# A change to a kernel

A Trainium2 kernel in Tile. Each change is traced through the code before it is run; then its result is given, and at the end why.

## The inputs

From the reference program:

~~~python
kernel_name = 'mk_recurrent_d1_jaxref_r8_b64d6f'
~~~

The reference program's inputs, by name, type and shape:

~~~text
L0_attn_hidden_states: float32 [4, 512, 256]
L0_attn_W_qkv: float32 [256, 8192]
L0_attn_W_z: float32 [256, 4096]
L0_attn_W_b: float32 [256, 32]
L0_attn_W_a: float32 [256, 32]
L0_attn_conv_w: float32 [8192, 4]
L0_attn_dt_bias: float32 [32]
L0_attn_A_log: float32 [32]
L0_attn_norm_w: float32 [128]
L0_attn_W_out: float32 [4096, 256]
L0_ffn_W_router: float32 [8, 256]
L0_ffn_W_sgate: float32 [1, 256]
L0_ffn_Ws_gate_up: float32 [256, 1408]
L0_ffn_Ws_down: float32 [704, 256]
L0_ffn_We_gate_up: float32 [8, 256, 352]
L0_ffn_We_down: float32 [8, 176, 256]
~~~

## The kernel

This version passes the check below. Parts that the changes do not touch are left out, as marked.

~~~python
# ... lines 1 to 3 stand in the diff
from concourse import mybir
from concourse.masks import make_identity, make_lower_triangular, make_upper_triangular
from concourse._compat import with_exitstack
F32 = mybir.dt.float32
AF = mybir.ActivationFunctionType
ALU = mybir.AluOpType
AX = mybir.AxisListType
PSUM = bass.MemoryType.PSUM
P = 128
B, T, D = 4, 512, 256
NT = B * T // P
TB = T // P
KT = D // P
NK, NV = 16, 32
REP = NV // NK
DH = 128
CONV = 4
E, I_MOE, I_SH = 8, 176, 704
NS = 2 * NV + E + 1
M = REP * TB
Q = P // 32
PITCH = 32 * P + 32
LAG = 7
# ... lines 27 to 30 left out
def col(ap, m):
    return ap.unsqueeze(2).to_broadcast([ap.shape[0], ap.shape[1], m])
@with_exitstack
def gated_delta_ffn_kernel(
    ctx: ExitStack,
    tc: tile.TileContext,
    x, w_qkv, w_z, w_b, w_a, conv_w, dt_bias, a_log, norm_w, w_out,
    w_router, w_sgate, ws_gate_up, ws_down, we_gate_up, we_down,
    out,
):
    nc = tc.nc
    x_t = x.flatten_outer_dims().rearrange("(t p) d -> p t d", p=P)
    out_t = out.flatten_outer_dims().rearrange("(t p) d -> p t d", p=P)
# ... lines 44 to 57 stand in the diff
    def mm3(out_, lh, ll, rh, rl, start, stop):
        nc.tensor.matmul(out_, lhsT=lh, rhs=rh, start=start, stop=False)
        nc.tensor.matmul(out_, lhsT=lh, rhs=rl, start=False, stop=False)
        nc.tensor.matmul(out_, lhsT=ll, rhs=rh, start=False, stop=stop)
    ident4 = const.tile([P, TB, P], F32, name="ident4")
    for c in range(TB):
        make_identity(nc, ident4[:, c, :])
    ident = ident4[:, 0, :]
    xh = const.tile([P, KT, NT * P], F32R, name="xh")
    xl = const.tile([P, KT, NT * P], F32R, name="xl")
    acc = const.tile([P, NT, D], F32, name="acc")
    cw = const.tile([P, 64, CONV], F32, name="cw")
    nw = const.tile([P, 1], F32, name="nw")
    neg_eg = const.tile([P, NT, NV], F32, name="neg_eg")
    eg_rest = const.tile([P, NT, NV], F32, name="eg_rest")
    eg_all = const.tile([P, NT, NV], F32, name="eg_all")
# ... lines 74 to 76 left out
    nc.gpsimd.memset(mhalf, -0.5)
    xts = [const.tile([P, M, P], F32, name=f"xt{i}") for i in range(2)]
    tfs = [const.tile([P, M, 64], F32, name=f"tf{i}") for i in range(2)]
    for a in (*xts, *tfs):
        nc.gpsimd.memset(a, 0.0)
    NR = 3 * NV + E + 1
# ... lines 83 to 88 stand in the diff
        slow = pre.tile([P, P], F32, name="slow")
        make_lower_triangular(nc, slow, 1.0, diag=False)
        ones = pre.tile([P, P], F32, name="ones")
        nc.gpsimd.memset(ones, 1.0)
        before = pre.tile([P, E, E], F32, name="before")
        nc.gpsimd.memset(before, 1.0)
        nc.gpsimd.affine_select(
            out=before, in_=before, pattern=[[1, E], [-1, E]], compare_op=ALU.is_gt,
            fill=0.0, base=0, channel_multiplier=0,
# ... lines 98 to 101 left out
        rs_rows = pre.tile([E + 1, D], F32, name="rs_rows")
        dtb = pre.tile([P, NV], F32, name="dtb")
        ea = pre.tile([P, NV], F32, name="ea")
        xbs = []
        for b in range(B):
            xb = pre.tile([P, TB, D], F32, name=f"xb{b}")
            nc.sync.dma_start(out=xb, in_=x_t[:, b * TB : (b + 1) * TB, :])
            xbs.append(xb)
        nc.scalar.dma_start(out=wsm[:, :, 0:NV], in_=w_b.rearrange("(k p) n -> p k n", p=P))
        nc.scalar.dma_start(out=wsm[:, :, NV : 2 * NV], in_=w_a.rearrange("(k p) n -> p k n", p=P))
        nc.scalar.dma_start(out=rs_rows[0:E, :], in_=w_router)
        nc.scalar.dma_start(out=rs_rows[E : E + 1, :], in_=w_sgate)
        nc.scalar.dma_start(out=dtb, in_=dt_bias.partition_broadcast(P))
# ... lines 115 to 121 stand in the diff
            wsm[:, :, 2 * NV : NS], pt[:, 0 : KT * 16].rearrange("p (k n) -> p k n", k=KT)[:, :, 0 : E + 1]
        )
        sm = pre.tile([P, NT, NS], F32, name="sm")
        for b in range(B):
            xb = xbs[b]
            st = pre2.tile([P, TB, 6], F32, name="st")
            mv = pre2.tile([P, TB, 2], F32, name="mv")
            for t in range(TB):
                nc.vector.bn_stats(st[:, t, :], xb[:, t, :])
                nc.vector.bn_aggr(mv[:, t, :], st[:, t, :])
# ... lines 132 to 134 left out
            nc.vector.reciprocal(rstd, sd)
            xn = pre2.tile([P, TB, D], F32, name="xn")
            for t in range(TB):
                nc.vector.tensor_scalar(
                    xn[:, t, :], xb[:, t, :], mv[:, t, 0:1], rstd[:, t : t + 1], ALU.subtract, ALU.mult
# ... lines 140 to 152 stand in the diff
                        pt[:, t * P : t * P + NS], lhsT=xnT[:, k, t * P : (t + 1) * P], rhs=wsm[:, k, :],
                        start=(k == 0), stop=(k == KT - 1),
                    )
            nc.vector.tensor_copy(
                sm[:, b * TB : (b + 1) * TB, :], pt.rearrange("p (t n) -> p t n", t=TB)[:, :, 0:NS]
            )
        cols = pre.tile([P, NT, NR], F32, name="cols")
        nc.scalar.activation(cols[:, :, 0:NV], sm[:, :, 0:NV], AF.Sigmoid)
        nc.scalar.activation(cols[:, :, NR - 1], sm[:, :, NS - 1], AF.Sigmoid)
        nc.scalar.activation(ea, ea, AF.Exp)
        av = pre.tile([P, NT, NV], F32, name="av")
        nc.vector.tensor_tensor(av, sm[:, :, NV : 2 * NV], bc(dtb, NT), ALU.add)
        sp = pre.tile([P, NT, NV], F32, name="sp")
        nc.scalar.activation(sp, av, AF.Abs)
        nc.scalar.activation(sp, sp, AF.Exp, scale=-1.0)
        s1 = pre.tile([P, NT, NV], F32, name="s1")
        nc.vector.tensor_scalar(s1, sp, 2.0, None, ALU.add)
        nc.vector.reciprocal(s1, s1)
        nc.vector.tensor_tensor(s1, s1, sp, ALU.mult)
        s2 = pre.tile([P, NT, NV], F32, name="s2")
        nc.vector.tensor_tensor(s2, s1, s1, ALU.mult)
        nc.vector.tensor_scalar(sp, s2, 1.0 / 17.0, None, ALU.mult)
        for n in (15, 13, 11, 9, 7, 5, 3):
            nc.vector.scalar_tensor_tensor(sp, sp, 1.0 / n, s2, ALU.add, ALU.mult)
        nc.vector.scalar_tensor_tensor(sp, sp, 1.0, s1, ALU.add, ALU.mult)
        nc.vector.tensor_scalar(av, av, 0.0, None, ALU.max)
        nc.vector.scalar_tensor_tensor(sp, sp, 2.0, av, ALU.mult, ALU.add)
        g = pre.tile([P, NT, NV], F32, name="g")
        nc.vector.scalar_tensor_tensor(g, sp, -1.0, bc(ea, NT), ALU.mult, ALU.mult)
        nc.vector.tensor_scalar(g, g, -256.0, None, ALU.max)
        nc.scalar.activation(cols[:, :, NV : 2 * NV], g, AF.Exp)
# ... lines 184 to 190 stand in the diff
        lg = sm[:, :, 2 * NV : 2 * NV + E]
        mx = pre.tile([P, NT], F32, name="mx")
        nc.vector.tensor_reduce(mx, lg, AX.X, ALU.max)
        pr = pre.tile([P, NT, E], F32, name="pr")
        nc.vector.tensor_tensor(pr, lg, col(mx, E), ALU.subtract)
        nc.scalar.activation(pr, pr, AF.Exp)
        nc.vector.tensor_reduce(mx, pr, AX.X, ALU.add)
        nc.vector.reciprocal(mx, mx)
        nc.vector.tensor_tensor(pr, pr, col(mx, E), ALU.mult)
        rank = pre.tile([P, NT, E], F32, name="rank")
        for t in range(NT):
            mine, other = col(pr[:, t, :], E), bc(pr[:, t, :], E)
            tie = pre2.tile([P, E, E], F32, name="tie")
            nc.vector.tensor_tensor(tie, other, mine, ALU.is_equal)
            nc.vector.tensor_tensor(tie, tie, before, ALU.mult)
            gt = pre2.tile([P, E, E], F32, name="gt")
            nc.vector.tensor_tensor(gt, other, mine, ALU.is_gt)
            nc.vector.tensor_tensor(gt, gt, tie, ALU.add)
            nc.vector.tensor_reduce(rank[:, t, :], gt, AX.X, ALU.add)
# ... lines 210 to 216 stand in the diff
        nc.vector.memset(rows[NV : 2 * NV, :, 0], 0.0)
        nc.sync.dma_start(out=rows_d, in_=rows.rearrange("p t n -> p (t n)"))
        for r in range(REP):
            nc.sync.dma_start(
                out=beta_d[:, :, r, :], in_=rows_d[r:NV:REP, :].rearrange("j (b t) -> j b t", b=B)
            )
    k_d = ctx.enter_context(tc.tile_pool(name="k_d", bufs=LAG + 4, space=DRAM))
    inv_d = ctx.enter_context(tc.tile_pool(name="inv_d", bufs=3, space=DRAM))
    wk_p = ctx.enter_context(tc.tile_pool(name="wk_p", bufs=2))
    kp = ctx.enter_context(tc.tile_pool(name="kp", bufs=2))
    sub = ctx.enter_context(tc.tile_pool(name="sub", bufs=1))
    def load(pool, src, n, name):
        raw = kp.tile([P, KT, n], F32, name="raw", tag="raw")
        nc.sync.dma_start(out=raw, in_=src.rearrange("(k p) n -> p k n", p=P))
        hi = pool.tile([P, KT, n], F32R, name=f"{name}h")
        lo = pool.tile([P, KT, n], F32R, name=f"{name}l")
        split(raw, hi, lo)
# ... lines 234 to 240 stand in the diff
                start=(k == 0), stop=(k == KT - 1),
            )
        nc.scalar.activation(dst, pm, AF.Copy, scale=cw[:, ct, CONV - 1 : CONV])
        for d in range(1, CONV):
            w_ = CONV - 1 - d
            nc.vector.scalar_tensor_tensor(
                dst[:, d:], pm[:, : T - d], cw[:, ct, w_ : w_ + 1], dst[:, d:], ALU.mult, ALU.add
            )
        nc.scalar.activation(dst, dst, AF.Silu)
    spilled, groups = {}, {}
    def keys(j, b):
        if b == 0:
            groups[j] = dict(
                wk=load(wk_p, w_qkv[:, (NK + j) * DH : (NK + j + 1) * DH], DH, "wk"),
                lb=sub.tile([P, 32, 32], F32, name="lb"),
            )
            groups[j]["beta"] = sub.tile([P, 32], F32, name="bb")
            nc.sync.dma_start(
                out=groups[j]["beta"], in_=beta_d[j].rearrange("b r (p t) -> (b r p) t", t=32)
            )
        gr = groups[j]
        abs_ = []
        for r in range(REP):
            a = kp.tile([P, T], F32, name="ab")
            nc.sync.dma_start(
                out=a, in_=rows_d[NV + REP * j + r, b * T : (b + 1) * T].partition_broadcast(P)
            )
            abs_.append(a)
# ... lines 269 to 274 stand in the diff
            nc.tensor.matmul(pk[:, cs], lhsT=kT[:, cs], rhs=kT[:, cs], start=True, stop=True)
        at = kp.tile([P, REP, T], F32, name="at")
        for r in range(REP):
            nc.vector.tensor_tensor_scan(
                ke[:, 1 + r, :], abs_[r], ident4.rearrange("p c t -> p (c t)"), 0.0, ALU.mult, ALU.add
            )
            nc.vector.tensor_tensor(at[:, r, :], pk, ke[:, 1 + r, :], ALU.mult)
        at_d = k_d.tile([M * Q * PITCH], F32, name="at_d")
        whole = at_d.rearrange("(m y) -> m y", m=M)[:, : P * P].rearrange("m (i t) -> i m t", i=P)
        nc.sync.dma_start(out=whole, in_=at.rearrange("p r (c t) -> p (r c) t", c=TB))
        ke_d = k_d.tile([P, (1 + REP) * T], F32, name="ke_d")
        nc.sync.dma_start(out=ke_d, in_=ke.rearrange("p n t -> p (n t)"))
        diag = at_d.rearrange("(p y) -> p y", y=PITCH)[:, : 32 * P].rearrange("p (i t) -> p i t", i=32)
# ... lines 288 to 293 stand in the diff
        w = sub.tile([P, 32, 32], F32, name="w")
        nn = sub.tile([P, 32], F32, name="nn")
        wd = w.rearrange("p t a -> p (t a)")[:, 0 : 32 * 32 : 33]
        ld = lb.rearrange("p i t -> p (i t)")[:, 0 : 32 * 32 : 33]
        nc.gpsimd.memset(w, 0.0)
        nc.vector.tensor_scalar(nn, ld, 1e-6, None, ALU.add)
        n_d = inv_d.tile([P, 32], F32, name="n_d")
        nc.sync.dma_start(out=n_d, in_=nn)
        rn = sub.tile([P, 32], F32, name="rn")
        nc.vector.reciprocal(rn, nn)
        cb = sub.tile([P, 32], F32, name="cb")
        nc.vector.tensor_tensor(cb, rn, beta, ALU.mult)
        nc.vector.tensor_copy(wd, cb)
        nc.gpsimd.tensor_tensor(lb, lb, bc(cb, 32), ALU.mult)
        n_r = sub.tile([B * M, P], F32, name="n_r")
        nc.sync.dma_start(out=n_r, in_=n_d.rearrange("(m q) t -> m (q t)", q=Q))
        pt = mm_bank()
        nc.tensor.transpose(pt[:, : B * M], n_r, ident[: B * M, : B * M])
        rk = wk_p.tile([P, B, TB], F32, name="rk")
        nc.vector.tensor_copy(rk, pt[:, : B * M].rearrange("p (b r c) -> p b r c", b=B, r=REP)[:, :, 0, :])
        nc.gpsimd.tensor_tensor(
            rk.rearrange("p b c -> p (b c)"), rk.rearrange("p b c -> p (b c)"), half, ALU.pow
        )
        gr["rk"] = rk
        yield
        for i in range(31):
            nt, na = 31 - i, i + 1
            tmp = sub.tile([P, 256], F32, name="tmp", bufs=2)
            tv = tmp[:, : nt * na].rearrange("p (t a) -> p t a", t=nt)
            nc.gpsimd.tensor_tensor(tv, col(lb[:, i, i + 1 :], na), bc(w[:, i, :na], nt), ALU.mult)
            nc.gpsimd.tensor_tensor(w[:, i + 1 :, :na], w[:, i + 1 :, :na], tv, ALU.subtract)
            yield
        w_d = inv_d.tile([P, 32 * 32], F32, name="w_d")
        nc.sync.dma_start(out=w_d, in_=w.rearrange("p t a -> p (t a)"))
        w2 = sub.tile([P, 32, 32], F32, name="w2")
        nc.vector.tensor_copy(w2, w.rearrange("p t a -> p a t"))
        w2_d = inv_d.tile([P, 32 * 32], F32, name="w2_d")
# ... lines 331 to 336 stand in the diff
        with tc.tile_pool(name="ff", bufs=1) as ff, tc.tile_pool(name="ff2", bufs=2) as ff2:
            we = ff.tile([P, KT, 2, E * I_MOE], F32, name="we")
            ws = ff.tile([P, KT, 2, I_SH], F32, name="ws")
            wdn = ff.tile([P, len(tiles), D], F32, name="wdn")
            for k in range(KT):
                for u in range(2):
                    nc.sync.dma_start(
# ... lines 344 to 365 stand in the diff
                    ul = ff2.tile([P, KT, 2, P], F32R, name="ul")
                    split(raw, uh[:, :, :, :m], ul[:, :, :, :m])
                    dh = ff2.tile([P, D], F32R, name="dh")
                    dl = ff2.tile([P, D], F32R, name="dl")
                    split(wdn[:m, n, :], dh[:m, :], dl[:m, :])
                    cb = ff2.tile([P, 2, T], F32, name="cbr")
                    if n < NE:
                        p0 = 0
                        while p0 < m:
                            e = (c0 + p0) // I_MOE
                            p1 = min(m, (e + 1) * I_MOE - c0)
                            row = rows_d[3 * NV + e, b0 * T : (b0 + 2) * T]
                            nc.sync.dma_start(
                                out=cb[p0:p1, :, :].rearrange("p b t -> p (b t)"), in_=row.partition_broadcast(p1 - p0)
                            )
                            p0 = p1
                    else:
                        row = rows_d[NR - 1, b0 * T : (b0 + 2) * T]
                        nc.sync.dma_start(
                            out=cb[:m, :, :].rearrange("p b t -> p (b t)"), in_=row.partition_broadcast(m)
# ... lines 386 to 392 stand in the diff
                                    p_[:m, :], uh[:, k, u, :m], ul[:, k, u, :m], xh[:, k, tok], xl[:, k, tok],
                                    start=(k == 0), stop=(k == KT - 1),
                                )
                        sg = ff2.tile([P, T], F32, name="sg")
                        nc.scalar.activation(sg[:m, :], pg[:m, :], AF.Silu)
                        nc.gpsimd.tensor_tensor(sg[:m, :], sg[:m, :], cb[:m, i, :], ALU.mult)
                        h = ff2.tile([P, T], F32, name="h")
                        nc.vector.tensor_tensor(h[:m, :], pu[:m, :], sg[:m, :], ALU.mult)
# ... lines 401 to 434 stand in the diff
        v0 = (2 * NK + REP * j) * DH
        gr["wv"] = load(wts, w_qkv[:, v0 : v0 + REP * DH], REP * DH, "wv")
        gr["wz"] = load(wts, w_z[:, j * REP * DH : (j + 1) * REP * DH], REP * DH, "wz")
        raw = kp.tile([P, REP, D], F32, name="raw", tag="raw")
        nc.sync.dma_start(
            out=raw, in_=w_out[j * REP * DH : (j + 1) * REP * DH, :].rearrange("(r p) d -> p r d", p=P)
        )
# ... lines 442 to 460 stand in the diff
            for m in range(M):
# ... lines 462 to 552 stand in the diff
                    mm3(
                        pz[:, t * 256 : (t + 1) * 256], xh[:, k, tok], xl[:, k, tok], gr["wz"][0][:, k, :],
# ... lines 555 to 566 stand in the diff
            tt = t0 + c
# ... lines 568 to 587 stand in the diff
                for r in range(REP):
                    nc.tensor.matmul(
                        pu[:, r * DH : (r + 1) * DH], lhsT=v["kte"][:, r, c, :], rhs=y[:, r, :], start=True, stop=True
# ... lines 591 to 597 stand in the diff
                            sn[:, r, :], st[:, r, :], eg_all[:, tt, h : h + 1], pu[:, r * DH : (r + 1) * DH],
                            ALU.mult, ALU.add,
                        )
            po = o_bank()
            if st is not None:
                for r in range(REP):
                    nc.tensor.matmul(
                        po[:, r * DH : (r + 1) * DH], lhsT=v["qe"][:, r, (c - 1) * P : c * P], rhs=st[:, r, :],
                        start=(r == 0), stop=False,
                    )
            for r in range(REP):
                nc.tensor.matmul(
                    po[:, r * DH : (r + 1) * DH], lhsT=ke[:, 1 + r, cs], rhs=y[:, r, :],
                    start=(st is None and r == 0), stop=(r == REP - 1),
                )
            st = sn
# ... lines 614 to 678 stand in the diff
    "L0_ffn_Ws_gate_up", "L0_ffn_Ws_down", "L0_ffn_We_gate_up", "L0_ffn_We_down",
]
_OUTS = [((B, T, D), "float32")]
def kernel(**inputs):
    import numpy as _np
    import concourse.bacc as _bacc
    from concourse.bass_utils import run_bass_kernel_spmd as _run
    nc = _bacc.Bacc("TRN2", target_bir_lowering=False, num_devices=1)
    arrays, args = {}, []
    for name in _INS:
        a = _np.ascontiguousarray(inputs[name])
        arrays[f"in_{name}_dram"] = a
        args.append(nc.dram_tensor(f"in_{name}_dram", a.shape, mybir.dt.from_np(a.dtype), kind="ExternalInput").ap())
    for i, (shape, dtype) in enumerate(_OUTS):
        dt = mybir.dt.from_np(_np.dtype(dtype))
        args.append(nc.dram_tensor(f"out_{i}_dram", shape, dt, kind="ExternalOutput").ap())
# ... lines 695 to 698 left out
~~~

## The check

Each version is built for the chip and then run in the instruction-level simulator with its race detector on. The run must end, and the outputs must be finite and agree with the reference within bounds. A version can fail by a data race, a semaphore race, a deadlock, NaN or inf, wrong values, a read of memory that it has not written, or a refusal by the build. The simulator fills memory that was never written with NaN and refuses most reads of bytes that still belong to an earlier tile. Tile gives a tile its slot at its first write; tiles of one tag take their slots in the order in which the code first writes them, while other ready work may be reordered; a deadlock over slots is found when the kernel is built.

## Change 1, to the kernel above

~~~diff
--- before.py
+++ after.py
@@ -1,3 +1,4 @@
+from collections import deque
 from contextlib import ExitStack
 import concourse.bass as bass
 import concourse.tile as tile
@@ -44,14 +45,12 @@
     const = ctx.enter_context(tc.tile_pool(name="const", bufs=1))
     ps = ctx.enter_context(tc.tile_pool(name="ps", bufs=2, space=PSUM))
     dram = ctx.enter_context(tc.tile_pool(name="dram", bufs=1, space=DRAM))
-    def bank(tag, bufs):
-        return ps.tile([P, 512], F32, tag=tag, bufs=bufs, name=f"ps_{tag}")
+    def bank(pool, tag, bufs):
+        return pool.tile([P, 512], F32, tag=tag, bufs=bufs, name=f"ps_{tag}")
+    def pj_bank():
+        return bank(ps, "pj", 2)
     def mm_bank():
-        return bank("mm", 4)
-    def rec_bank():
-        return bank("rec", 2)
-    def o_bank():
-        return bank("o", 2)
+        return bank(ps, "mm", 2)
     def split(src, hi, lo):
         nc.scalar.copy(hi, src)
         nc.vector.tensor_tensor(lo, src, hi.bitcast(F32), ALU.subtract)
@@ -83,6 +82,10 @@
     rows_d = dram.tile([NR, NT * P], F32, name="rows_d")
     beta_d = dram.tile([NK, B, REP, T], F32, name="beta_d")
     gate_d = dram.tile([B, P, TB, D], F32, name="gate_d")
+    phase = ExitStack()
+    ps4 = phase.enter_context(tc.tile_pool(name="ps4", bufs=4, space=PSUM))
+    def big_bank():
+        return bank(ps4, "big", 4)
     with tc.tile_pool(name="pre", bufs=1) as pre, tc.tile_pool(name="pre2", bufs=2) as pre2:
         upper = pre.tile([P, P], F32, name="upper")
         make_upper_triangular(nc, upper, 1.0, diag=True)
@@ -115,7 +118,7 @@
         nc.scalar.dma_start(out=ea, in_=a_log.partition_broadcast(P))
         nc.scalar.dma_start(out=nw, in_=norm_w.unsqueeze(1))
         nc.scalar.dma_start(out=cw, in_=conv_w.rearrange("(c p) w -> p c w", p=P))
-        pt = mm_bank()
+        pt = big_bank()
         for k in range(KT):
             nc.tensor.transpose(pt[:, k * 16 : k * 16 + E + 1], rs_rows[:, k * P : (k + 1) * P], ident[: E + 1, : E + 1])
         nc.vector.tensor_copy(
@@ -140,13 +143,13 @@
                 )
             xnT = pre2.tile([P, KT, T], F32, name="xnT")
             for k in range(KT):
-                pt = mm_bank()
+                pt = big_bank()
                 for t in range(TB):
                     nc.tensor.transpose(pt[:, t * P : (t + 1) * P], xn[:, t, k * P : (k + 1) * P], ident)
                 nc.scalar.copy(xnT[:, k, :], pt)
                 tok = slice(b * T, (b + 1) * T)
                 split(pt, xh[:, k, tok], xl[:, k, tok])
-            pt = mm_bank()
+            pt = big_bank()
             for t in range(TB):
                 for k in range(KT):
                     nc.tensor.matmul(
@@ -184,7 +187,7 @@
         gf = g.rearrange("p t h -> p (t h)")
         eg = cols[:, :, 2 * NV : 3 * NV]
         for lhs, dst in ((upper, eg), (slow, eg_rest), (ones, eg_all)):
-            pt = mm_bank()
+            pt = big_bank()
             nc.tensor.matmul(pt, lhsT=lhs, rhs=gf, start=True, stop=True)
             nc.scalar.activation(dst, pt.rearrange("p (t h) -> p t h", t=NT), AF.Exp)
         nc.vector.tensor_scalar(neg_eg, eg, -1.0, None, ALU.mult)
@@ -210,7 +213,7 @@
         nc.vector.scalar_tensor_tensor(cols[:, :, 3 * NV : 3 * NV + E], rank, 2.0, pr, ALU.is_lt, ALU.mult)
         rows = pre.tile([NR, NT, P], F32, name="rows")
         for b in range(B):
-            pt = mm_bank()
+            pt = big_bank()
             for t in range(TB):
                 nc.tensor.transpose(pt[:NR, t * P : (t + 1) * P], cols[:, b * TB + t, :], ident)
             nc.scalar.copy(rows[:, b * TB : (b + 1) * TB, :], pt[:NR, :].rearrange("p (t n) -> p t n", t=TB))
@@ -234,7 +237,7 @@
         return hi, lo
     def channels(w, cols_, ct, b, dst):
         tok = slice(b * T, (b + 1) * T)
-        pm = mm_bank()
+        pm = pj_bank()
         for k in range(KT):
             mm3(
                 pm, w[0][:, k, cols_], w[1][:, k, cols_], xh[:, k, tok], xl[:, k, tok],
@@ -269,6 +272,7 @@
         ke = kp.tile([P, 1 + REP, T], F32, name="ke")
         kT = ke[:, 0, :]
         channels(gr["wk"], slice(0, DH), NK + j, b, kT)
+        yield
         pk = mm_bank()
         for c in range(TB):
             cs = slice(c * P, (c + 1) * P)
@@ -288,6 +292,9 @@
         n = M * Q
         nc.sync.dma_start(out=gr["lb"][b * n : (b + 1) * n, :, :], in_=diag[:, :, 0:32])
         spilled[j, b] = dict(at=whole, ke=ke_d)
+        if b == B - 1:
+            pending.append(substitute(j))
+        yield
     def substitute(j):
         gr = groups[j]
         lb, beta = gr["lb"], gr["beta"]
@@ -331,6 +338,11 @@
         nc.sync.dma_start(out=w2_d, in_=w2.rearrange("p a t -> p (a t)"))
         gr["w"], gr["w2"] = w_d, w2_d
         yield
+    pending = []
+    def work(n):
+        for _ in range(n):
+            if pending and next(pending[0], 0) == 0:
+                pending.pop(0)
     def ffn():
         NE = E * I_MOE // P
         tiles = [(n * P, P) for n in range(NE)] + [(n, min(P, I_SH - n)) for n in range(0, I_SH, P)]
@@ -344,22 +356,32 @@
                         out=we[:, k, u, :].rearrange("p (e i) -> p e i", e=E),
                         in_=we_gate_up[:, k * P : (k + 1) * P, u * I_MOE : (u + 1) * I_MOE].rearrange("e p i -> p e i"),
                     )
+            nc.sync.dma_start(
+                out=wdn[:, 0:NE, :],
+                in_=we_down.rearrange("e i d -> (e i) d").rearrange("(n p) d -> p n d", p=P),
+            )
             for k in range(KT):
                 nc.sync.dma_start(
                     out=ws[:, k, :, :],
                     in_=ws_gate_up[k * P : (k + 1) * P, :].rearrange("p (u i) -> p u i", u=2),
                 )
-            nc.sync.dma_start(
-                out=wdn[:, 0:NE, :],
-                in_=we_down.rearrange("e i d -> (e i) d").rearrange("(n p) d -> p n d", p=P),
-            )
             full = I_SH // P
             nc.sync.dma_start(
                 out=wdn[:, NE : NE + full, :], in_=ws_down[: full * P, :].rearrange("(n p) d -> p n d", p=P)
             )
             nc.sync.dma_start(out=wdn[: I_SH - full * P, NE + full, :], in_=ws_down[full * P :, :])
+            yield
+            def down(n, m, pd2, hh, hl, dh, dl):
+                for t in range(TB):
+                    ts_ = slice(t * P, (t + 1) * P)
+                    mm3(
+                        pd2[t // 2][:, (t % 2) * D : (t % 2 + 1) * D],
+                        hh[:m, ts_], hl[:m, ts_], dh[:m, :], dl[:m, :],
+                        start=(n == 0 and t % 2 == 0), stop=(n == len(tiles) - 1 and t % 2 == 1),
+                    )
             for b0 in range(0, B, 2):
-                pds = [[rec_bank(), rec_bank()], [o_bank(), o_bank()]]
+                pds = [[big_bank(), big_bank()] for _ in range(2)]
+                last = None
                 for n, (c0, m) in enumerate(tiles):
                     raw = (we if n < NE else ws)[:, :, :, c0 : c0 + m]
                     uh = ff2.tile([P, KT, 2, P], F32R, name="uh")
@@ -386,7 +408,7 @@
                         )
                     for i in range(2):
                         tok = slice((b0 + i) * T, (b0 + i + 1) * T)
-                        pg, pu = mm_bank(), mm_bank()
+                        pg, pu = pj_bank(), pj_bank()
                         for u, p_ in enumerate((pg, pu)):
                             for k in range(KT):
                                 mm3(
@@ -401,34 +423,51 @@
                         hh = ff2.tile([P, T], F32R, name="hh")
                         hl = ff2.tile([P, T], F32R, name="hl")
                         split(h[:m, :], hh[:m, :], hl[:m, :])
-                        for t in range(TB):
-                            ts_ = slice(t * P, (t + 1) * P)
-                            pd = pds[i][t // 2][:, (t % 2) * D : (t % 2 + 1) * D]
-                            mm3(
-                                pd, hh[:m, ts_], hl[:m, ts_], dh[:m, :], dl[:m, :],
-                                start=(n == 0 and t % 2 == 0), stop=(n == len(tiles) - 1 and t % 2 == 1),
-                            )
+                        if last:
+                            down(*last)
+                        last = (n, m, pds[i], hh, hl, dh, dl)
+                        yield
+                down(*last)
                 for i in range(2):
                     for h_ in range(2):
                         gt = ff2.tile([P, 2, D], F32, name="gt")
                         nc.scalar.activation(gt.rearrange("p t d -> p (t d)"), pds[i][h_], AF.Silu)
                         nc.sync.dma_start(out=gate_d[b0 + i][:, 2 * h_ : 2 * h_ + 2, :], in_=gt)
     steps = [(j, b) for j in range(NK) for b in range(B)]
-    pending = []
-    def work(n):
-        for _ in range(n):
-            if pending and next(pending[0], 0) == 0:
-                pending.pop(0)
-    for n in range(LAG):
-        keys(*steps[n])
-        if n == B - 1:
-            pending.append(substitute(0))
-            work(100)
-    ffn()
+    def first_keys():
+        for n in range(LAG):
+            yield from keys(*steps[n])
+    ahead = first_keys()
+    next(ahead)
+    for i, _ in enumerate(ffn()):
+        if i % 3 == 0:
+            next(ahead, None)
+        work(1)
+    for _ in ahead:
+        work(2)
+    while pending:
+        work(1)
+    phase.close()
+    ps_c = ctx.enter_context(tc.tile_pool(name="ps_c", bufs=1, space=PSUM))
     wts = ctx.enter_context(tc.tile_pool(name="wts", bufs=2))
     mg = ctx.enter_context(tc.tile_pool(name="mg", bufs=1))
     cv = ctx.enter_context(tc.tile_pool(name="cv", bufs=2))
     rc = ctx.enter_context(tc.tile_pool(name="rc", bufs=2))
+    halves = {}
+    for tag, n in (("rec", 2), ("o", 1)):
+        halves[tag] = deque()
+        for i in range(n):
+            t = ps_c.tile([P, 2, 256], F32, name=f"ps_{tag}{i}")
+            halves[tag] += [t[:, 0, :], t[:, 1, :]]
+    def half_bank(tag):
+        halves[tag].rotate(-1)
+        return halves[tag][-1]
+    def rec_bank():
+        return half_bank("rec")
+    def o_bank():
+        return half_bank("o")
+    def mg_bank():
+        return ps_c.tile([P, 512], F32, name="ps_mg", tag="mg")
     def load_group(j):
         gr = groups[j]
         gr["wq"] = load(wts, w_qkv[:, j * DH : (j + 1) * DH], DH, "wq")
@@ -442,19 +481,35 @@
         wo = wts.tile([P, REP, D], F32, name="wo")
         nc.scalar.activation(wo, raw, AF.Copy, scale=nw)
         gr["wo"] = wo
-    def merge(n):
+    loaded = {}
+    def fetch_inverse(n):
         j, b = steps[n]
         gr, xt, tf = groups[j], xts[n % 2], tfs[n % 2]
         at = mg.tile([P, M, P], F32, name="at_m")
         nc.sync.dma_start(out=at, in_=spilled[j, b]["at"])
         w2 = gr["w2"].rearrange("(b m q) (i t) -> b q i m t", b=B, m=M, i=32)
         w1 = gr["w"].rearrange("(b m q) (t a) -> b q t m a", b=B, m=M, t=32)
+        for q in range(Q - 1):
+            qs = slice(32 * q, 32 * q + 32)
+            nc.sync.dma_start(out=tf[qs, :, 32 * (q % 2) : 32 * (q % 2) + 32], in_=w1[b, q])
         for q in range(Q):
             qs = slice(32 * q, 32 * q + 32)
             nc.sync.dma_start(out=xt[qs, :, qs], in_=w2[b, q])
-            if q < Q - 1:
-                nc.sync.dma_start(out=tf[qs, :, 32 * (q % 2) : 32 * (q % 2) + 32], in_=w1[b, q])
-        py = mm_bank()
+        loaded.setdefault(n, {})["at"] = at
+    def fetch_keys(n):
+        j, b = steps[n]
+        ke = cv.tile([P, 1 + REP, T], F32, name="ke2")
+        nc.sync.dma_start(out=ke.rearrange("p n t -> p (n t)"), in_=spilled[j, b]["ke"])
+        qe = cv.tile([P, REP, (TB - 1) * P], F32, name="qe")
+        nc.sync.dma_start(
+            out=qe,
+            in_=rows_d[2 * NV + REP * j : 2 * NV + REP * (j + 1), b * T + P : (b + 1) * T].partition_broadcast(P),
+        )
+        loaded.setdefault(n, {}).update(ke=ke, qe=qe)
+    def merge(n):
+        xt, tf, at = xts[n % 2], tfs[n % 2], loaded[n]["at"]
+        pb = mg_bank()
+        py, px = pb[:, : M * 32], pb[:, M * 32 :]
         y = mg.tile([P, M, 32], F32, name="y")
         for a in (0, 64):
             lo, up = slice(a, a + 32), slice(a + 32, a + 64)
@@ -462,91 +517,115 @@
                 nc.tensor.matmul(
                     py[up, m * 32 : m * 32 + 32], lhsT=at[lo, m, up], rhs=tf[lo, m, 0:32], start=True, stop=True
                 )
-            nc.vector.tensor_scalar(
-                y[up, :, :].rearrange("p m t -> p (m t)"), py[up, 0 : M * 32], -1.0, None, ALU.mult
-            )
-        px = mm_bank()
+            nc.vector.tensor_scalar(y[up, :, :].rearrange("p m t -> p (m t)"), py[up, :], -1.0, None, ALU.mult)
+        yield
         for a in (0, 64):
             lo, up = slice(a, a + 32), slice(a + 32, a + 64)
             for m in range(M):
                 nc.tensor.matmul(
                     px[lo, m * 32 : m * 32 + 32], lhsT=y[up, m, :], rhs=xt[up, m, up], start=True, stop=True
                 )
-            nc.scalar.copy(xt[lo, :, up], px[lo, 0 : M * 32].rearrange("p (m t) -> p m t", m=M))
+            nc.scalar.copy(xt[lo, :, up], px[lo, :].rearrange("p (m t) -> p m t", m=M))
         up = slice(32, 64)
         for m in range(M):
             nc.tensor.matmul(
                 px[up, m * 32 : m * 32 + 32], lhsT=xt[up, m, up], rhs=y[up, m, :], start=True, stop=True
             )
-        nc.scalar.copy(tf[up, :, 0:32], px[up, 0 : M * 32].rearrange("p (m t) -> p m t", m=M))
-        py = mm_bank()
+        nc.scalar.copy(tf[up, :, 0:32], px[up, :].rearrange("p (m t) -> p m t", m=M))
+        yield
+        pb = mg_bank()
         for m in range(M):
             nc.tensor.matmul(
-                py[64:, m * 64 : m * 64 + 64], lhsT=at[0:64, m, 64:], rhs=tf[0:64, m, :], start=True, stop=True
+                pb[64:, m * 64 : m * 64 + 64], lhsT=at[0:64, m, 64:], rhs=tf[0:64, m, :], start=True, stop=True
             )
         y2 = mg.tile([P, M, 64], F32, name="y2")
-        nc.scalar.activation(y2[64:, :, :].rearrange("p m t -> p (m t)"), py[64:, :], AF.Copy, scale=-1.0)
-        px = mm_bank()
+        nc.scalar.activation(y2[64:, :, :].rearrange("p m t -> p (m t)"), pb[64:, :], AF.Copy, scale=-1.0)
+        yield
         for m in range(M):
             nc.tensor.matmul(
-                px[0:64, m * 64 : m * 64 + 64], lhsT=y2[64:, m, :], rhs=xt[64:, m, 64:], start=True, stop=True
-            )
-        nc.scalar.copy(xt[0:64, :, 64:], px[0:64, :].rearrange("p (m t) -> p m t", m=M))
-        return xt
-    def values(n):
+                pb[0:64, m * 64 : m * 64 + 64], lhsT=y2[64:, m, :], rhs=xt[64:, m, 64:], start=True, stop=True
+            )
+        nc.scalar.copy(xt[0:64, :, 64:], pb[0:64, :].rearrange("p (m t) -> p m t", m=M))
+        loaded[n]["xt"] = xt
+        yield
+    def fill(n):
+        mine = n < len(steps)
+        k_next = n + LAG - 1
+        kg = keys(*steps[k_next]) if k_next < len(steps) else iter(())
+        if not mine:
+            for _ in kg:
+                yield
+            return
         j, b = steps[n]
         gr, t0 = groups[j], b * TB
-        heads = slice(REP * j, REP * j + REP)
-        ke = cv.tile([P, 1 + REP, T], F32, name="ke2")
-        nc.sync.dma_start(out=ke.rearrange("p n t -> p (n t)"), in_=spilled[j, b]["ke"])
+        v = loaded[n]
+        fetch_keys(n)
+        ke, qe = v["ke"], v["qe"]
         kT = ke[:, 0, :]
-        n1 = (TB - 1) * P
-        qe = cv.tile([P, REP, n1], F32, name="qe")
-        nc.sync.dma_start(
-            out=qe,
-            in_=rows_d[2 * NV + REP * j : 2 * NV + REP * (j + 1), b * T + P : (b + 1) * T].partition_broadcast(P),
-        )
+        mr = merge(n)
+        def transposed(src, cs_):
+            pt = mm_bank()
+            for c in cs_:
+                nc.tensor.transpose(pt[:, c * P : (c + 1) * P], src[:, c * P : (c + 1) * P], ident)
+            return pt
         qT = cv.tile([P, T], F32, name="qT")
         channels(gr["wq"], slice(0, DH), j, b, qT)
+        yield
+        vr = cv.tile([P, TB, REP, DH], F32, name="vr")
+        vT = []
+        for r in range(REP):
+            a = cv.tile([P, T], F32, name="vT")
+            channels(gr["wv"], slice(r * DH, (r + 1) * DH), 2 * NK + REP * j + r, b, a)
+            vT.append(a)
+            yield
+            if r == 0:
+                next(mr)
+                yield
+        pt = transposed(qT, range(TB))
+        nq = cv.tile([P, TB], F32, name="nq")
+        for c in range(TB):
+            junk = cv.tile([P, DH], F32, name="junk")
+            nc.scalar.activation(junk, pt[:, c * P : (c + 1) * P], AF.Square, accum_out=nq[:, c : c + 1])
+        nc.vector.tensor_scalar(nq, nq, DH * 1e-6, DH * 1e-12, ALU.mult, ALU.add)
+        for r in range(REP):
+            nc.gpsimd.tensor_tensor(qe[:, r, :], qe[:, r, :], qT[:, P:], ALU.mult)
+        yield
+        next(mr)
+        yield
         pq = mm_bank()
         for c in range(TB):
             cs = slice(c * P, (c + 1) * P)
             nc.tensor.matmul(pq[:, cs], lhsT=kT[:, cs], rhs=qT[:, cs], start=True, stop=True)
         for r in range(REP):
             nc.vector.tensor_tensor(ke[:, 1 + r, :], pq, ke[:, 1 + r, :], ALU.mult)
-            nc.gpsimd.tensor_tensor(qe[:, r, :], qe[:, r, :], qT[:, P:], ALU.mult)
-        pt = mm_bank()
-        nq = cv.tile([P, TB], F32, name="nq")
-        for c in range(TB):
-            nc.tensor.transpose(pt[:, c * P : (c + 1) * P], qT[:, c * P : (c + 1) * P], ident)
-        for c in range(TB):
-            junk = cv.tile([P, DH], F32, name="junk")
-            nc.scalar.activation(
-                junk, pt[:, c * P : (c + 1) * P], AF.Square, accum_out=nq[:, c : c + 1]
-            )
-        nc.vector.tensor_scalar(nq, nq, DH * 1e-6, DH * 1e-12, ALU.mult, ALU.add)
-        pt = mm_bank()
-        for c in range(TB - 1):
-            nc.tensor.transpose(pt[:, c * P : (c + 1) * P], kT[:, c * P : (c + 1) * P], ident)
+        yield
+        next(mr)
+        yield
+        next(kg, None)
+        yield
+        for r in range(REP):
+            pt = transposed(vT[r], range(TB))
+            nc.vector.tensor_tensor(
+                vr[:, :, r, :], pt.rearrange("p (c d) -> p c d", c=TB), col(gr["rk"][:, b, :], DH), ALU.mult
+            )
+            yield
+        next(mr)
+        if n + 1 < len(steps):
+            fetch_inverse(n + 1)
+        yield
+        pt = transposed(kT, range(TB - 1))
         kte = cv.tile([P, REP, TB - 1, DH], F32, name="kte")
         for r in range(REP):
             nc.vector.tensor_tensor(
-                kte[:, r, :, :], pt[:, :n1].rearrange("p (c d) -> p c d", c=TB - 1),
+                kte[:, r, :, :], pt[:, : (TB - 1) * P].rearrange("p (c d) -> p c d", c=TB - 1),
                 col(eg_rest[:, t0 : t0 + TB - 1, REP * j + r], DH), ALU.mult,
             )
-        vr = cv.tile([P, TB, REP, DH], F32, name="vr")
-        for r in range(REP):
-            vT = cv.tile([P, T], F32, name="vT")
-            channels(gr["wv"], slice(r * DH, (r + 1) * DH), 2 * NK + REP * j + r, b, vT)
-            pt = mm_bank()
-            for c in range(TB):
-                nc.tensor.transpose(pt[:, c * P : (c + 1) * P], vT[:, c * P : (c + 1) * P], ident)
-            nc.vector.tensor_tensor(
-                vr[:, :, r, :], pt.rearrange("p (c d) -> p c d", c=TB), col(gr["rk"][:, b, :], DH), ALU.mult
-            )
+        yield
+        next(kg, None)
+        yield
         zs = cv.tile([P, TB, REP * DH], F32, name="zs")
         for tp in range(TB // 2):
-            pz = mm_bank()
+            pz = pj_bank()
             for t in range(2):
                 tok = slice((t0 + 2 * tp + t) * P, (t0 + 2 * tp + t + 1) * P)
                 for k in range(KT):
@@ -555,12 +634,45 @@
                         gr["wz"][1][:, k, :], start=(t == 0 and k == 0), stop=(t == 1 and k == KT - 1),
                     )
             nc.scalar.activation(zs[:, 2 * tp : 2 * tp + 2, :].rearrange("p t n -> p (t n)"), pz, AF.Silu)
-        return dict(ke=ke, qe=qe, nq=nq, kte=kte, vr=vr, zs=zs)
-    def recur(n, v, xt):
+            yield
+        v.update(nq=nq, kte=kte, vr=vr, zs=zs)
+    deferred = deque()
+    def tail():
+        if deferred:
+            deferred.popleft()()
+    def recur(n):
         j, b = steps[n]
-        t0, wo = b * TB, groups[j]["wo"]
+        v = loaded.pop(n)
+        t0, wo, xt = b * TB, groups[j]["wo"], v["xt"]
         heads = [REP * j + r for r in range(REP)]
         ke, zs, vr = v["ke"], v["zs"], v["vr"]
+        def gated(c, po, rs):
+            for r in range(REP):
+                rd = slice(r * DH, (r + 1) * DH)
+                nc.vector.scalar_tensor_tensor(
+                    zs[:, c, rd], po[:, rd], rs[:, r : r + 1], zs[:, c, rd], ALU.mult, ALU.mult
+                )
+        def turn(c, ogT):
+            pt = mm_bank()
+            for i in range(2 * REP):
+                nc.tensor.transpose(
+                    pt[:, i * P : (i + 1) * P], zs[:, c - 1 + i // REP, (i % REP) * DH : (i % REP + 1) * DH], ident
+                )
+            nc.scalar.copy(ogT.rearrange("p n t -> p (n t)"), pt)
+        def project(c, ogT):
+            pp = mm_bank()
+            for i in range(2 * REP):
+                nc.tensor.matmul(
+                    pp[:, (i // REP) * D : (i // REP + 1) * D], lhsT=ogT[:, i, :], rhs=wo[:, i % REP, :],
+                    start=(i == 0), stop=(i == 2 * REP - 1),
+                )
+            dst = acc[:, t0 + c - 1 : t0 + c + 1, :].rearrange("p t d -> p (t d)")
+            if j == 0:
+                nc.vector.tensor_copy(dst, pp)
+            else:
+                nc.vector.tensor_tensor(dst, dst, pp, ALU.add)
+            if j == NK - 1:
+                finish(t0 + c - 1)
         st = None
         for c in range(TB):
             cs = slice(c * P, (c + 1) * P)
@@ -568,20 +680,26 @@
             if st is not None:
                 pks = rec_bank()
                 nc.tensor.matmul(
-                    pks[:, :256], lhsT=ke[:, 0, cs], rhs=st.rearrange("p r d -> p (r d)"), start=True, stop=True
+                    pks, lhsT=ke[:, 0, cs], rhs=st.rearrange("p r d -> p (r d)"), start=True, stop=True
                 )
                 for r, h in enumerate(heads):
                     nc.vector.scalar_tensor_tensor(
                         vr[:, c, r, :], pks[:, r * DH : (r + 1) * DH], neg_eg[:, tt, h : h + 1], vr[:, c, r, :],
                         ALU.mult, ALU.add,
                     )
+                yield
+            tail()
+            yield
             pw = rec_bank()
             for r in range(REP):
                 nc.tensor.matmul(
                     pw[:, r * DH : (r + 1) * DH], lhsT=xt[:, r * TB + c, :], rhs=vr[:, c, r, :], start=True, stop=True
                 )
             y = rc.tile([P, REP, DH], F32, name="yy")
-            nc.scalar.copy(y.rearrange("p r d -> p (r d)"), pw[:, :256])
+            nc.scalar.copy(y.rearrange("p r d -> p (r d)"), pw)
+            yield
+            tail()
+            yield
             sn = None
             if c < TB - 1:
                 pu = rec_bank()
@@ -591,7 +709,7 @@
                     )
                 sn = rc.tile([P, REP, DH], F32, name="sn", bufs=3)
                 if st is None:
-                    nc.vector.tensor_copy(sn.rearrange("p r d -> p (r d)"), pu[:, :256])
+                    nc.vector.tensor_copy(sn.rearrange("p r d -> p (r d)"), pu)
                 else:
                     for r, h in enumerate(heads):
                         nc.vector.scalar_tensor_tensor(
@@ -614,65 +732,48 @@
             ss = rc.tile([P, REP], F32, name="ss")
             for r in range(REP):
                 junk = rc.tile([P, DH], F32, name="junk2")
-                nc.scalar.activation(
-                    junk, po[:, r * DH : (r + 1) * DH], AF.Square, accum_out=ss[:, r : r + 1]
-                )
+                nc.scalar.activation(junk, po[:, r * DH : (r + 1) * DH], AF.Square, accum_out=ss[:, r : r + 1])
             rs = rc.tile([P, REP], F32, name="rs")
             nc.vector.scalar_tensor_tensor(
                 rs, ss, 1.0 / DH, v["nq"][:, c : c + 1].to_broadcast([P, REP]), ALU.mult, ALU.add
             )
             nc.gpsimd.tensor_tensor(rs, rs, mhalf[:, :REP], ALU.pow)
-            for r in range(REP):
-                rd = slice(r * DH, (r + 1) * DH)
-                nc.vector.scalar_tensor_tensor(zs[:, c, rd], po[:, rd], rs[:, r : r + 1], zs[:, c, rd], ALU.mult, ALU.mult)
+            deferred.append(lambda c=c, po=po, rs=rs: gated(c, po, rs))
             if c % 2 == 1:
-                pt = mm_bank()
-                for i in range(2 * REP):
-                    nc.tensor.transpose(
-                        pt[:, i * P : (i + 1) * P], zs[:, c - 1 + i // REP, (i % REP) * DH : (i % REP + 1) * DH], ident
-                    )
                 ogT = rc.tile([P, 2 * REP, P], F32, name="ogT")
-                nc.scalar.copy(ogT.rearrange("p n t -> p (n t)"), pt)
-                pp = mm_bank()
-                for i in range(2 * REP):
-                    nc.tensor.matmul(
-                        pp[:, (i // REP) * D : (i // REP + 1) * D], lhsT=ogT[:, i, :], rhs=wo[:, i % REP, :],
-                        start=(i == 0), stop=(i == 2 * REP - 1),
-                    )
-                dst = acc[:, tt - 1 : tt + 1, :].rearrange("p t d -> p (t d)")
-                if j == 0:
-                    nc.vector.tensor_copy(dst, pp)
-                else:
-                    nc.vector.tensor_tensor(dst, dst, pp, ALU.add)
-            yield
-    def finish(b):
-        t0 = b * TB
-        for i in range(2):
-            ts_ = slice(t0 + 2 * i, t0 + 2 * i + 2)
-            xb = rc.tile([P, 2, D], F32, name="xb", tag="ogT")
-            nc.sync.dma_start(out=xb, in_=x_t[:, ts_, :])
-            gb = cv.tile([P, 2, D], F32, name="gb", tag="vT")
-            nc.sync.dma_start(out=gb, in_=gate_d[b][:, 2 * i : 2 * i + 2, :])
-            a = acc[:, ts_, :]
-            nc.vector.tensor_tensor(a, a, gb, ALU.mult)
-            nc.vector.tensor_tensor(xb, xb, a, ALU.add)
-            nc.sync.dma_start(out=out_t[:, ts_, :], in_=xb)
+                deferred.append(lambda c=c, ogT=ogT: turn(c, ogT))
+                deferred.append(lambda c=c, ogT=ogT: project(c, ogT))
+            yield
+            tail()
+            yield
+    def finish(t):
+        ts_ = slice(t, t + 2)
+        xb = rc.tile([P, 2, D], F32, name="xb")
+        nc.sync.dma_start(out=xb, in_=x_t[:, ts_, :])
+        gb = rc.tile([P, 2, D], F32, name="gb")
+        nc.sync.dma_start(out=gb, in_=gate_d[t // TB][:, t % TB : t % TB + 2, :])
+        a = acc[:, ts_, :]
+        nc.vector.tensor_tensor(a, a, gb, ALU.mult)
+        nc.vector.tensor_tensor(xb, xb, a, ALU.add)
+        nc.sync.dma_start(out=out_t[:, ts_, :], in_=xb)
+    n_fill, n_recur = 19, 23
     load_group(0)
-    nxt = (merge(0), values(0))
+    fetch_inverse(0)
+    for _ in fill(0):
+        pass
     for n, (j, b) in enumerate(steps):
-        xt, v = nxt
-        if b == B - 2 and j + 1 < NK:
+        if b == 1 and j + 1 < NK:
             load_group(j + 1)
-        for _ in recur(n, v, xt):
-            work(4)
-        if n + 1 < len(steps):
-            nxt = (merge(n + 1), values(n + 1))
-        if n + LAG < len(steps):
-            keys(*steps[n + LAG])
-            if steps[n + LAG][1] == B - 1:
-                pending.append(substitute(steps[n + LAG][0]))
-        if j == NK - 1:
-            finish(b)
+        rec, done = recur(n), 0
+        for i, _ in enumerate(fill(n + 1)):
+            work(1)
+            while done < (i + 1) * n_recur // n_fill:
+                next(rec, None)
+                done += 1
+        for _ in rec:
+            work(1)
+    while deferred:
+        tail()
 _INS = [
     "L0_attn_hidden_states", "L0_attn_W_qkv", "L0_attn_W_z", "L0_attn_W_b", "L0_attn_W_a", "L0_attn_conv_w",
     "L0_attn_dt_bias", "L0_attn_A_log", "L0_attn_norm_w", "L0_attn_W_out", "L0_ffn_W_router", "L0_ffn_W_sgate",
~~~

### Trace

1. Inventory, in diff order.
 - A `deque` import. `bank` takes a pool; `ps` keeps "pj" 2 and "mm" 2; `rec_bank`/`o_bank` move.
 - A `phase` stack holds `ps4` with tag "big", 4 banks; the preamble uses it.
 - `channels` uses "pj". `keys` becomes a generator with two yields and appends `substitute(j)` itself.
 - `work` moves up. `ffn` becomes a generator, its `wdn` load moves, and the down matmuls lag one unit through `last`.
 - The prologue interleaves `ffn`, keys and substitution, then closes `phase` and opens `ps_c`: rec 2 banks in halves, o 1 bank in halves, mg 1.
 - `merge` splits into `fetch_inverse` and a four-yield generator; `values` becomes `fill`, which fetches the next inverse.
 - `recur` gets finer yields and a `deferred` queue; `finish` works per pair of tiles; the main loop interleaves `recur(n)` with `fill(n + 1)`.

2. PSUM space. First phase: 2 + 2 + 4 = 8 banks. After `phase.close()`: 4 + 2 (rec) + 1 (o) + 1 (mg) = 8. Each `[P, 2, 256]` F32 tile is 2 KiB, one bank. This meets the 8 banks exactly.

3. FFN lag. Does `down(*last)` read tiles already recycled? At unit (n, 1), `last` is (n, 0), so two `hh`/`hl` live with bufs=2. At (n+1, 0), `last` holds dh(n) beside dh(n+1), again two. `down(*last)` after the loop comes before the SILU reads, and `last = None` restarts the second pass. The stop flag stays on the last n. The four `pds` tiles fill "big". All reads precede reuse.

4. Half banks. `rotate(-1)` then `[-1]` yields t0a, t0b, t1a, t1b. Rec groups are single matmuls with start=True. The Trainium skill's PSUM page says such a start clears bits of the whole bank, not data, so a finished half survives. For `po`, r=0 starts and r=1 finds clear bits and overwrites; the ke matmuls then accumulate. The next po(c+1) group begins with qe products needing sn_c, which follows y_c. In program order no two po groups interleave.

5. Is po(c) overwritten before the deferred `gated(c)`? The o tag has two halves. Each chunk calls `tail()` three times. Chunk 0: gated0 is appended and popped by the third tail. Chunk 1: gated1, turn1, project1 appended; gated1 popped. Chunk 2: turn1, project1, then gated2. Chunk 3 is like chunk 1, and its turn/project go in the next step's chunk 0. So gated(c) is always emitted before po(c+1). The last project runs under `while deferred`. `wo(j)` is last used in (j+1, 0), before `load_group(j+2)` at b == 1.

6. Merge banks. `py` and `px` split one bank, columns 0-255 and 256-511. Into quadrant 32-63, py comes from row tile 0 and px from row tile 32, but px depends on `y`, which was read from py. All four `next(mr)` calls in `fill` match the four yields; the fourth sets `loaded[n]["xt"]`.

7. Keys count. `first_keys` covers steps 0..6. `fill(0)` has k_next = 0 + 7 - 1 = 6, so step 6 = (1, 2) runs twice. It rewrites its lb slice with equal data before `substitute(1)` exists, and b is not 3, so nothing is appended twice. Spills number 8. Redundant only.

8. Yields of `fill`: qT 1; vT r=0 2; merge 3; vT r=1 4; nq 5; merge 6; pq 7; merge 8; kg 9; vr 10, 11; merge plus `fetch_inverse(n + 1)` 12; kte 13; kg 14; zs 15, 16. Sixteen, against `n_fill` = 19. Does the mismatch lose work? Trip 16 gives done = 16*23//19 = 19, and `for _ in rec` drains the other 4. `recur` has 5 + 3*6 = 23 yields, matching `n_recur`.

9. Is `gr["w"]` set before use? `substitute(1)` is appended just before yield 14 in iteration 0: works 14, 15, 16 plus 4 drained = 7. Iteration 1 adds 20, giving 27; iteration 2 adds 11 before `fetch_inverse(4)`, giving 38, and 33 are needed. No KeyError. lb(2) with bufs=1 waits for readers of lb(1), which are VectorE and GpSimd ops needing nothing from lb(2), so no cycle.

10. The inverse buffers. `fetch_inverse(n)` uses `xts[n % 2]`, and `xts` has `range(2)` entries. In iteration m, `recur(m)` reads `xts[m % 2]` through `lhsT=xt[:, r * TB + c, :]`. At the same time `fill(m + 1)` calls `fetch_inverse(m + 2)`, the same parity. Where is recur then? That call is emitted after yield 11; the loop body at i=10 raised done to 11*23//19 = 253//19 = 13.

11. Recur trips: next 1 tail; 2 pw of c=0; 3; 4 po; 5; 6 pks of c=1; 7; 8 pw of c=1; 9; 10 po; 11; 12 pks of c=2; 13 tail; 14 pw of c=2; 18 pks of c=3; 20 pw of c=3. After 13 trips, the pw matmuls of c=2 and c=3 have not been emitted.

12. Consequence for m=0: `nc.sync.dma_start(out=xt[qs, :, qs], in_=w2[b, q])` puts step 2's four diagonal blocks, for all m index values, into `xts[0]`. Then pw for c=2 and c=3 of step 0 is traced after it. Tile orders accesses as traced, so these matmuls wait for the DMA and read batch 2's diagonals with batch 0's merged off-diagonals. This is ordered, hence no race, and const tiles are never recycled, hence no stale-tile refusal. In the removed code, `merge(n + 1)` was built after `recur(n)` and touched the other parity, so this overlap is new.

13. Does it spare any step? Steps m = 0..61 are all hit, since `fill(m + 1)` has a next step whenever m + 2 < 64. Chunks 2 and 3 are wrong in nearly every head, and the block is beta over the key norms times the local inverse of a different batch. The values are finite but unrelated, and feed `acc` and the output. `tfs` is safe: only `merge` reads it, within fill.

14. Remaining: `ke2`, `qe` with bufs=2 hold steps m and m+1 only, and so does `zs` once the deferred `turn` of step m-1 is emitted; `at_m` is refetched after its last merge read; `finish` follows the accumulation in `project`. No operand moves to an illegal memory.

15. Weighing: the build and ordering checks show no stop. The parity overwrite is certain on every schedule, since it is fixed by emission order. The forecast is finite, wrong outputs.

Verdict before the run: it gives wrong values (chance of passing: 4 in 100).

### Result

The version was refused by the build.

~~~text
ValueError: Not enough space for pool "rc" with 18.125 kb per partition, max_allocated=0 in MemoryType.SB. There was 11.5 kb per partition left
  Pool allocated at kernel.py:455
  line 797, in kernel: gated_delta_ffn_kernel(tc, *args)
~~~

## Trying a fix

The message gives 18.125 kb as the demand of pool "rc" and 11.5 kb as what remains per partition. From the code, "yy" takes 2, "sn" 3, "junk2" 1, "ogT" 4, "xb" 4 and "gb" 4 kb; "ss" and "rs" at two padded 32-byte slots each add 0.125. The change set it off by giving `xb` and `gb` tags of their own in `rc`; before, they borrowed "ogT" and "vT". A repair must save 6.625 kb. One buffer each saves only 4, and borrowing "vT" in `cv` would wait on tiles still held by `fill`. Sharing "ogT", whose tile `project` has just consumed, saves 8. Steps 10 to 12 also hold: the fetch into `xts[n % 2]` precedes two `pw` reads. A third 4 kb buffer would not fit, so the fetch must follow `recur`.

~~~diff
--- before.py
+++ after.py
@@ -611,6 +611,4 @@
             yield
         next(mr)
-        if n + 1 < len(steps):
-            fetch_inverse(n + 1)
         yield
         pt = transposed(kT, range(TB - 1))
@@ -749,7 +747,7 @@
     def finish(t):
         ts_ = slice(t, t + 2)
-        xb = rc.tile([P, 2, D], F32, name="xb")
+        xb = rc.tile([P, 2, D], F32, name="xb", tag="ogT")
         nc.sync.dma_start(out=xb, in_=x_t[:, ts_, :])
-        gb = rc.tile([P, 2, D], F32, name="gb")
+        gb = rc.tile([P, 2, D], F32, name="gb", tag="ogT")
         nc.sync.dma_start(out=gb, in_=gate_d[t // TB][:, t % TB : t % TB + 2, :])
         a = acc[:, ts_, :]
@@ -762,4 +760,5 @@
     for _ in fill(0):
         pass
+    fetch_inverse(1)
     for n, (j, b) in enumerate(steps):
         if b == 1 and j + 1 < NK:
@@ -773,4 +772,6 @@
         for _ in rec:
             work(1)
+        if n + 2 < len(steps):
+            fetch_inverse(n + 2)
     while deferred:
         tail()
~~~

The pool falls to 10.125 kb against 11.5. `xb` and `gb` take the two "ogT" slots only after `project` has emitted its reads, and the next `turn` comes after `finish`, so no cycle over slots appears. Each inverse is now fetched after the last `pw` of the same parity and before its own `merge`; "at_m" is free by then. The main remaining risk is a fault in ordering or half-bank use that the space refusal hid. Chance of passing: 77 in 100.

The patched version passed the check.

The run confirms that the patched version passes in the simulator; it was not run on a chip. It cures both faults, but neither hunk ran alone, so the parity hunk is not proven singly. "so the fetch must follow `recur`" is too strong: only the loads into `xt` need to wait for the last `pw`; those into `at` and `tf` could stay in `fill`. `fill(0)` still runs `keys` for step 6 again.

## Why change 1 failed

A pool must fit in the SBUF left beside the pools that are open with it, and each new tag adds its tile size times `bufs`. The rule comes from the build's refusal. In the earlier kernel `finish` kept within it by borrowing slots through `tag="ogT"` in `rc` and `tag="vT"` in `cv`, so its two tiles added no space.

On a chip. The build refuses this version, so no program exists and nothing reaches a chip.

The trace in hindsight. No step added up SBUF. Step 2 summed PSUM only. Step 14 passed `finish` on its order of accumulation, and step 1 did not record that its tiles lost their shared tags. Step 15's "the build and ordering checks show no stop" therefore rested on an unchecked total.

The printed shapes give, in KiB, about 69 for `const`, 4 for `wk_p`, 28 for `kp`, 15 for `sub`, 24 for `wts`, 7 for `mg` and 49 for `cv`. That is 196 before small tiles. With what `rc` asks for, the sum passes the roughly 208 KiB usable that the Trainium skill's SBUF page gives.

The parity overwrite of steps 10 to 13 recounts correctly: 13 trips precede the fetch, and `pw` for c=2 and c=3 comes later. Its effect was not run, since the build refusal comes first. The patched version does not have it: `fetch_inverse(n + 2)` is emitted after `recur(n)` is drained, and `fetch_inverse(1)` before the loop.

To carry over. When a change drops the `tag=` by which a tile shared another's slots, count it as new tiles times `bufs`, and sum the pools open at that point against the usable SBUF before studying order.
